# Reworked tail for the last two pairs: pair 30's normalisation moved to GPSIMD and ScalarE, and the final gate product issued in two column groups

A Trainium2 kernel in raw Bass, reviewed for correctness before it was run.

## The reference

~~~python
import numpy as np
import jax
import jax.numpy as jnp
def _softmax(x, axis=-1):
    return jax.nn.softmax(x, axis=axis)
def _gelu(x):
    return jax.nn.gelu(x, approximate=True)
def _silu(x):
    return jax.nn.silu(x)
def _sigmoid(x):
    return jax.nn.sigmoid(x)
def _layernorm(x, axis=-1, eps=1e-05):
    m = jnp.mean(x, axis=axis, keepdims=True)
    v = jnp.var(x, axis=axis, keepdims=True)
    return (x - m) / jnp.sqrt(v + eps)
def _scatter_add(tgt, idx, src, axis=0):
    return tgt.at[idx].add(src)
def _segment_sum(src, seg, n):
    return jax.ops.segment_sum(src, seg, n)
kernel_name = 'mk_adj_seq_d1_adj_r2_39fcec'
def setup_inputs(seed: int=0):
    np.random.seed(seed)
    _w = jnp.asarray
    def _rec_inputs():
        import jax
        import jax.numpy as jnp
        _gk = jax.random.key(seed)
        x = 0.0003765 + 1 * jax.random.normal(jax.random.fold_in(_gk, 1), (64, 128, 256), jnp.float32)
        _w = (1.0 + jnp.arange(128, dtype=jnp.float32)) ** (-0.5)
        _w = _w / _w.mean()
        _pij = jnp.clip(0.0625 * _w[:, None] * _w[None, :], 0.0, 1.0)
        _a = jax.random.uniform(jax.random.fold_in(_gk, 2), (64, 128, 128)) < _pij
        adj = _a.astype(jnp.int32)
        return (x, adj)
    x, adj = _rec_inputs()
    def _L0_gnn_setup():
        import jax, jax.numpy as jnp
        import numpy as np
        B, N, H, D = (8, 512, 256, 4)
        EPS = 1e-08
        LN_EPS = 1e-05
        def _linear(x, W, b):
            return x @ W.T + b
        key = jax.random.key(seed)
        ks = jax.random.split(key, 20)
        inp = {'adj': jax.random.randint(ks[0], (B, N, N), 0, D + 1, dtype=jnp.int32), 'relative_pos': jax.random.randint(ks[1], (B, N, N), 0, 16, dtype=jnp.int32), 'hid': jax.random.normal(ks[2], (B, N, H), dtype=jnp.float32), 'Wd': jax.random.normal(ks[3], (H, D * H), dtype=jnp.float32) * (1.0 / np.sqrt(D * H)), 'bd': jnp.zeros((H,), jnp.float32)}
        s = 1.0 / np.sqrt(H)
        for i, nm in enumerate(['ri', 'rh', 'zi', 'zh', 'ni', 'nh']):
            inp['W' + nm] = jax.random.normal(ks[4 + i], (H, H), dtype=jnp.float32) * s
            inp['b' + nm] = jnp.zeros((H,), jnp.float32)
        inp['gamma'] = jnp.ones((H,), jnp.float32)
        inp['beta'] = jnp.zeros((H,), jnp.float32)
        return inp
    _L0_gnn_all = _L0_gnn_setup()
    _L0_gnn_in = {k: v for k, v in _L0_gnn_all.items() if k in ('Wd', 'bd', 'Wri', 'bri', 'Wrh', 'brh', 'Wzi', 'bzi', 'Wzh', 'bzh', 'Wni', 'bni', 'Wnh', 'bnh', 'gamma', 'beta')}
    del _L0_gnn_all
    return {'x': x, 'adj': adj, 'L0_gnn_Wd': _L0_gnn_in['Wd'], 'L0_gnn_bd': _L0_gnn_in['bd'], 'L0_gnn_Wri': _L0_gnn_in['Wri'], 'L0_gnn_bri': _L0_gnn_in['bri'], 'L0_gnn_Wrh': _L0_gnn_in['Wrh'], 'L0_gnn_brh': _L0_gnn_in['brh'], 'L0_gnn_Wzi': _L0_gnn_in['Wzi'], 'L0_gnn_bzi': _L0_gnn_in['bzi'], 'L0_gnn_Wzh': _L0_gnn_in['Wzh'], 'L0_gnn_bzh': _L0_gnn_in['bzh'], 'L0_gnn_Wni': _L0_gnn_in['Wni'], 'L0_gnn_bni': _L0_gnn_in['bni'], 'L0_gnn_Wnh': _L0_gnn_in['Wnh'], 'L0_gnn_bnh': _L0_gnn_in['bnh'], 'L0_gnn_gamma': _L0_gnn_in['gamma'], 'L0_gnn_beta': _L0_gnn_in['beta']}
def reference(x, adj, L0_gnn_Wd, L0_gnn_bd, L0_gnn_Wri, L0_gnn_bri, L0_gnn_Wrh, L0_gnn_brh, L0_gnn_Wzi, L0_gnn_bzi, L0_gnn_Wzh, L0_gnn_bzh, L0_gnn_Wni, L0_gnn_bni, L0_gnn_Wnh, L0_gnn_bnh, L0_gnn_gamma, L0_gnn_beta):
    import jax
    import jax.numpy as jnp
    def _L0_gnn_ref(adj, relative_pos, hid, Wd, bd, Wri, bri, Wrh, brh, Wzi, bzi, Wzh, bzh, Wni, bni, Wnh, bnh, gamma, beta):
        import jax, jax.numpy as jnp
        import numpy as np
        B, N, H, D = (8, 512, 256, 4)
        EPS = 1e-08
        LN_EPS = 1e-05
        def _linear(x, W, b):
            return x @ W.T + b
        dt = hid.dtype
        labels = jnp.arange(1, D + 1, dtype=adj.dtype)
        mask = (adj[None] == labels[:, None, None, None]).astype(dt)
        weight = mask / (jnp.sum(mask, axis=-1, keepdims=True) + EPS)
        agg = jnp.einsum('dbmn,bnh->bmdh', weight, hid).reshape(hid.shape[0], hid.shape[1], D * H)
        out = jax.nn.relu(_linear(agg, Wd, bd))
        r = jax.nn.sigmoid(_linear(out, Wri, bri) + _linear(hid, Wrh, brh))
        z = jax.nn.sigmoid(_linear(out, Wzi, bzi) + _linear(hid, Wzh, bzh))
        n = jnp.tanh(_linear(out, Wni, bni) + r * _linear(hid, Wnh, bnh))
        out = (1.0 - z) * n + z * hid
        mu = jnp.mean(out, axis=-1, keepdims=True)
        var = jnp.var(out, axis=-1, keepdims=True)
        return (out - mu) / jnp.sqrt(var + LN_EPS) * gamma + beta
    x = _L0_gnn_ref(adj, adj, x, L0_gnn_Wd, L0_gnn_bd, L0_gnn_Wri, L0_gnn_bri, L0_gnn_Wrh, L0_gnn_brh, L0_gnn_Wzi, L0_gnn_bzi, L0_gnn_Wzh, L0_gnn_bzh, L0_gnn_Wni, L0_gnn_bni, L0_gnn_Wnh, L0_gnn_bnh, L0_gnn_gamma, L0_gnn_beta)
    return x
_drawn_inputs = setup_inputs
def setup_inputs(seed=0):
    import zlib
    import numpy as np
    out = dict(_drawn_inputs(seed))
    spreads = {'L0_gnn_bd': (0.0, 0.1),
     'L0_gnn_bri': (0.0, 0.66),
     'L0_gnn_brh': (0.0, 0.615),
     'L0_gnn_bzi': (0.0, 0.1),
     'L0_gnn_bzh': (0.0, 0.1),
     'L0_gnn_bni': (0.0, 0.1),
     'L0_gnn_bnh': (0.0, 0.1),
     'L0_gnn_gamma': (1.0, 0.2),
     'L0_gnn_beta': (0.0, 0.1)}
    factors = {'L0_gnn_Wri': 2.797}
    for name, (base, spread) in spreads.items():
        noise = np.random.default_rng([zlib.crc32(name.encode()), seed]).standard_normal(out[name].shape)
        drawn = base * np.exp(spread * noise) if base else spread * noise
        out[name] = jnp.asarray(drawn.astype(out[name].dtype))
    for name, factor in factors.items():
        out[name] = (out[name] * factor).astype(out[name].dtype)
    return out
~~~

## The kernel before

This version passed the check below.

Parts that the change does not touch are left out, as marked.

~~~python
import concourse.bass as bass
from concourse import mybir
from contextlib import ExitStack
GRAPHS, N, H, D = 64, 128, 256, 4
EPS, LN_EPS = 1e-8, 1e-5
HC = H // 128
PAIRS = GRAPHS // 2
LAG_GATES = 2
LAG_MIX = LAG_GATES + 1
LAG_NORM = LAG_MIX + 1
STEPS = PAIRS + LAG_NORM
XRING = 4
BODY = XRING
HEAD = 2
YS = 4
YPAIRS = PAIRS - YS
FIRST = 6
ROUNDS = 6
LAST = FIRST + ROUNDS * BODY
ODD, EVEN = 1, 0
GATE = 3 * 128
A21, A22, A11, A12, S1, S3, S2, S4 = range(8)
B11, B21, B22, T1, T2, T3, T4, B12 = range(8)
WBLOCKS = 8
PLAIN = 3
ASKED = (B11, B21, B12, B22, T1, T2, T3, T4)
PLAIN_BLOCKS = ASKED[:4]
SUMS = ASKED[4:]
def gnn_kernel(nc, x, xT, adjT, wdT, wgT, bd, vectors, out):
    f32, f32r, bf16, i32 = mybir.dt.float32, mybir.dt.float32r, mybir.dt.bfloat16, mybir.dt.int32
    ALU, ACT = mybir.AluOpType, mybir.ActivationFunctionType
    ctx = ExitStack()
    with ctx:
        def sb(name, shape, dt=f32):
            return ctx.enter_context(nc.sbuf_tensor(name, shape, dt))
        def bank(name):
            return ctx.enter_context(nc.psum_tensor(name, [128, 512], f32))
        def sem(name):
            return ctx.enter_context(nc.semaphore(name))
# ... lines 40 to 79 left out
        wo_f = shared[:, 8 * H + 8 * GATE:8 * H + 16 * GATE].rearrange("p (b f) -> p b f", b=8)
        def later(at, parts):
            return shared[:, at:at + parts * 512]
        u2_sb, u3_sb = later(0, 1), later(512, 1)
        c_sb = later(1024, 4).rearrange("p (g j f) -> p g j f", g=2, j=2)
        rz_sb = later(3072, 2).rearrange("p (g j f) -> p g j f", g=2, j=2)
        pre_n = later(4096, 1)
        n_sb = later(7168, 1)
        u2_y, u3_y = later(7680, 1), later(4608, 1)
        from_n = later(5120, 1)
        z_part = later(5632, 1)
        normed = later(6144, 2).rearrange("p (k g f) -> p k g f", k=2, g=2)
        sides = lambda t: t.rearrange("p (g f) -> p g f", g=2)
        scratch = x_f[:, :, :, :].rearrange("p k b n -> p (k b n)")
        end_rz = scratch[:, 0:1024].rearrange("p (g j f) -> p g j f", g=2, j=2)
        end_pre = sides(scratch[:, 1024:1536])
        end_out = sides(scratch[:, 1536:2048])
        end_rn = out_rows
        end_part = sides(o_sums[:, 0:4, :].rearrange("p b n -> p (b n)"))
        end_stats = sb("end_stats", [128, 2, 6])
        end_mv = sb("end_mv", [128, 2, 2])
        end_ve = sb("end_ve", [128, 2])
        end_rstd = sb("end_rstd", [128, 2])
        half_bias = sb("half_bias", [128, 512])
        more_vec = x_rows[:, 0, :, :].rearrange("p g f -> p (g f)")
        wd_sum_of = {w: x_rows[:, place, :, :].rearrange("p g f -> p (g f)") for w, place in ((T3, 1), (T1, 0), (T2, 0), (T4, 1))}
        y_bank = [bank("y_bank0"), bank("y_bank1")]
        y_alpha, y_gamma = y_bank
        p_bank = bank("p_bank")
        alpha = bank("alpha")
        beta = bank("beta")
        gamma = bank("gamma")
        t_bank = bank("t_bank")
        mix = bank("mix")
        gate_bank = {(ODD, 0): y_bank[0], (ODD, 1): y_bank[1], (EVEN, 0): p_bank, (EVEN, 1): beta}
        first_bank = {(EVEN, 0): alpha, (EVEN, 1): gamma, (ODD, 0): beta, (ODD, 1): mix}
        end_nh = gamma[:, 0:128]
        end_n, end_d, end_mix = sides(alpha[:, :]), sides(gamma[:, :]), (y_bank[0][:, 0:H], t_bank[:, 0:H])
        x_loaded = [sem("x_loaded0"), sem("x_loaded1")]
        adj_loaded = [sem("adj_loaded0"), sem("adj_loaded1")]
        rows_loaded = [sem("rows_loaded0"), sem("rows_loaded1")]
        wd_loaded = [sem(f"wd_loaded{t}") for t in range(2 * HC)]
# ... lines 122 to 224 left out
        end_nh_ready = sem("end_nh_ready")
        end_r_ready = sem("end_r_ready")
        end_z_ready = sem("end_z_ready")
        end_rn_ready = sem("end_rn_ready")
        end_pre_ready = sem("end_pre_ready")
        end_n_ready = sem("end_n_ready")
        end_d_ready = sem("end_d_ready")
        end_part_ready = sem("end_part_ready")
        end_mix_ready = sem("end_mix_ready")
        end_stats_ready = sem("end_stats_ready")
        end_mv_ready = sem("end_mv_ready")
        end_ve_ready = sem("end_ve_ready")
        end_rstd_ready = sem("end_rstd_ready")
        end_centred = sem("end_centred")
        end_ready = [sem("end_ready0"), sem("end_ready1")]
        late_r_ready = sem("late_r_ready")
        late_scaled = sem("late_scaled")
        late_ready = sem("late_ready")
        result_ready = sem("result_ready")
        def run_steps(eng, plain_step, step):
            for i in range(HEAD, FIRST):
                (plain_step if i < YS else step)(i, lambda n, k=1: n)
            with eng.Fori(0, ROUNDS) as rnd:
                for i in range(FIRST, FIRST + BODY):
                    step(i, lambda n, k=1: rnd * (BODY * k) + n)
            for i in range(LAST, PAIRS):
                step(i, lambda n, k=1: n)
        def has_pair(k):
            return 0 <= k < PAIRS
        def half(b):
            return slice(b * 512, (b + 1) * 512)
        def split_lo(dst, full, hi):
            return dst, full, hi.bitcast(f32), ALU.subtract
        def wd_block(w):
            if w in (T1, T2, T3):
                return wdt_hi[:, w - T1, :], wdt_lo[:, w - T1, :]
            c, b = {B11: (0, 0), B21: (1, 0), B22: (1, 1), T4: (0, 1)}[w]
# ... lines 262 to 269 left out
        def _(sp):
# ... lines 271 to 278 left out
            load_x(1, 1)
            def load_gates(part, dst, signal):
                src = wgT[part].rearrange("p (b f) -> p b f", b=4)
                sp.dma_start(dst[:, 0:PLAIN, :], src[:, 0:PLAIN, :]).then_inc(signal, 16)
                sp.dma_start(dst[:, B12, :], src[:, PLAIN, :]).then_inc(signal, 16)
            load_gates(0, wx_f, wx_loaded)
            load_adj(1, 1)
# ... lines 286 to 288 left out
            load_gates(1, wo_f, wo_loaded)
            sp.dma_start(vec_rows[:, :], vectors[0:4 * H].partition_broadcast(128)).then_inc(vec_loaded, 16)
            sp.dma_start(half_bias[:, :], vectors[4 * H:6 * H].partition_broadcast(128)).then_inc(vec_loaded, 16)
            sp.dma_start(more_vec[:, :], vectors[6 * H:8 * H].partition_broadcast(128)).then_inc(vec_loaded, 16)
# ... lines 293 to 347 left out
        def _(pe):
# ... lines 349 to 562 left out
            def fast_step(i, up):
# ... lines 564 to 625 left out
                pe.wait_ge(yl21_ready, up(n))
                pe.wait_ge(yl22_ready, up(n))
                p_products(i, 0, False)
                pe.wait_ge(u2_ready, up(q))
# ... lines 630 to 633 left out
            def tail():
                q, last, slot = PAIRS - 2, PAIRS - 1, (PAIRS - 1) % XRING
                def product(dst, left, w, k=q):
                    three_passes(dst[:, 0:GATE], x_hi[:, k % XRING, left, :], x_lo[:, k % XRING, left, :],
                                 wx_hi[:, w, :], wx_lo[:, w, :])
                    return three_passes(dst[:, 128:512], o_hi[:, k % 2, left - 1, :], o_lo[:, k % 2, left - 1, :],
                                        wo_hi[:, w, :], wo_lo[:, w, :])
                def from_x(key):
                    pe.wait_ge(seeded[key], 1)
                    return plain_x(gate_bank[key], key, slot)
                def from_o(key):
                    plain_o(gate_bank[key], key, last % 2).then_inc(gates_done[key], 1)
                pe.wait_ge(u3_ready, q - 1)
                product(alpha, A22, T4, q - 1).then_inc(p4_done, 1)
                pe.wait_ge(yl11_ready, YPAIRS)
                pe.wait_ge(yl12_ready, YPAIRS)
                pe.wait_ge(out_ready, 2 * PAIRS - 1)
                p_products(last, 1, False)
# ... lines 652 to 665 left out
                product(beta, A12, B21).then_inc(p2_done, 1)
                pe.wait_ge(u2_ready, PAIRS - 2)
                product(alpha, S3, T3).then_inc(p7_done, 1)
                pe.wait_ge(wx_ready, WBLOCKS)
                pe.wait_ge(wo_ready, WBLOCKS)
                from_x((ODD, 0))
                pe.wait_ge(u3_ready, PAIRS - 2)
                product(alpha, A22, T4).then_inc(p4_done, 1)
                pe.wait_ge(c22_ready, PAIRS - 1)
                product(gamma, S4, B22).then_inc(p3_done, 1)
                pe.wait_ge(olo_ready, PAIRS)
                from_o((ODD, 0))
                from_x((ODD, 1))
                from_o((ODD, 1))
                from_x((EVEN, 0))
                from_x((EVEN, 1)).then_inc(x_gates_done, 1)
                from_o((EVEN, 0))
                pe.wait_ge(end_nh_ready, 1)
                from_o((EVEN, 1))
            head()
            run_steps(pe, step, fast_step)
            tail()
        @block.scalar
        def _(act):
            load_wd(act, 1, 0)
            load_wd(act, 1, 1)
            act.wait_ge(ident_zero, 1)
            nc.scalar.activation(warm[:, :], power[:, 0:1], ACT.Sigmoid)
            act.wait_ge(x_loaded[0], 16)
            nc.scalar.activation(x_hi[:, 0, 0:4, :], x_f[:, 0, 0:4, :], ACT.Copy).then_inc(xhi0_ready, 1)
            for b in range(2):
                for c in range(HC):
                    act.wait_ge(wd_loaded[b * HC + c], 16)
                    nc.scalar.activation(wd_hi[:, c, half(b)], wd_f[:, c, half(b)], ACT.Copy)\
                        .then_inc(wd_hi_ready, 1)
            def weights_x(w):
                if w in PLAIN_BLOCKS:
# ... lines 703 to 706 left out
            def weights_o(w):
                if w in PLAIN_BLOCKS:
                    act.wait_ge(wo_loaded, 32)
                else:
                    act.wait_ge(wo_sum, 4)
                nc.scalar.activation(wo_hi[:, w, :], wo_f[:, w, :], ACT.Copy).then_inc(wo_hi_ready, 1)
            def weights_d(w, n):
                act.wait_ge(wdt_sum, n)
                nc.scalar.activation(wd_block(w)[0], wd_sum_of[w], ACT.Copy).then_inc(wdt_hi_ready, 1)
            def head():
                def y_high(k, g, b):
                    act.wait_ge(y_done[b], 2 * k + g + 1)
                    nc.scalar.activation(y_hi[:, g, half(b)], y_bank[b][:, :], ACT.Copy).then_inc(yhi_ready[b], 1)
                def scale(k, g):
                    act.wait_ge(p_first, 2 * k + g + 1)
                    act.wait_ge(ratio_ready, k + 1)
                    for b in range(2):
                        nc.scalar.activation(p_bank[:, b * H:(b + 1) * H], p_bank[:, b * H:(b + 1) * H], ACT.Copy,
                                             scale=ratio[:, k % 2, g, b:b + 1]).then_inc(p_scaled, 1)
                y_high(0, 0, 0)
                act.wait_ge(x_loaded[1], 16)
# ... lines 728 to 747 left out
                nc.scalar.activation(o_hi[:, 0, 0:3, :], t_bank[:, N:4 * N].rearrange("p (b n) -> p b n", b=3), ACT.Relu)\
                    .then_inc(oshi_ready, 1)
                nc.scalar.activation(o_hi[:, 0, 3, :], t_bank[:, 0:N], ACT.Relu).then_inc(ohi_ready, 1)
                scale(1, 0)
                act.wait_ge(ohi_ready, 1)
# ... lines 753 to 755 left out
                act.wait_ge(banks_marked, 1)
                nc.scalar.activation(alpha[:, :], vec_rows[:, 0:512], ACT.Copy).then_inc(alpha_loaded, 1)
                weights_x(B22)
                weights_o(B22)
# ... lines 760 to 962 left out
            def tail():
# ... lines 964 to 972 left out
                def tanh(k):
                    act.wait_ge(pre_ready, k + 1)
                    act.wait_ge(mix_ready, k)
                    nc.scalar.activation(n_sb[:, :], pre_n[:, :], ACT.Tanh).then_inc(tanh_ready, 1)
                def evict(g, src, done, signal, k=last - 1):
                    act.wait_ge(done, k + 1)
                    act.wait_ge(pre_ready, k)
                    act.wait_ge(rz_ready, k)
                    nc.scalar.activation(c_sb[:, g, 0, :], src[:, :], ACT.Copy).then_inc(signal, 1)
                def scale_norm(k):
                    act.wait_ge(scaled_ready, 2 * k + 2)
                    act.wait_ge(rstd_ready, k + 1)
                    act.wait_ge(stored[k % 2], 16 * (k // 2))
                    for g in range(2):
                        nc.scalar.activation(normed[:, k % 2, g, :], mix[:, g * H:(g + 1) * H], ACT.Copy,
                                             scale=rstd[:, g:g + 1]).then_inc(late_scaled, 1)
                def end_gate(key, signal):
                    act.wait_ge(gates_done[key], 1)
                    nc.scalar.activation(end_rz[:, key[0], key[1], :], gate_bank[key][:, 128:GATE], ACT.Sigmoid)\
                        .then_inc(signal, 1)
                def end_tanh(g, n):
                    act.wait_ge(end_pre_ready, n)
# ... lines 995 to 998 left out
                for b in range(2):
                    nc.scalar.activation(p_bank[:, b * H:(b + 1) * H], p_bank[:, b * H:(b + 1) * H], ACT.Copy,
                                         scale=ratio[:, last % 2, 1, b:b + 1]).then_inc(p_scaled, 1)
                act.wait_ge(c21_ready, last - 1)
                nc.scalar.activation(alpha[:, :], vec_rows[:, 0:512], ACT.Copy).then_inc(alpha_loaded, 1)
                act.wait_ge(c12_ready, last - 1)
                nc.scalar.activation(gamma[:, :], bias_step[:, :], ACT.Copy).then_inc(gamma_loaded, 1)
# ... lines 1006 to 1008 left out
                sigmoid(last - 2)
                act.wait_ge(yl21_ready, YPAIRS)
                seed((ODD, 0), vec_rows[:, 0:512])
                act.wait_ge(p6_done, last)
# ... lines 1013 to 1016 left out
                nc.scalar.activation(o_hi[:, last % 2, 0:3, :], t_bank[:, N:4 * N].rearrange("p (b n) -> p b n", b=3),
                                     ACT.Relu)
                nc.scalar.activation(o_hi[:, last % 2, 3, :], t_bank[:, 0:N], ACT.Relu).then_inc(ohi_ready, 1)
                act.wait_ge(ohi_ready, PAIRS)
                nc.scalar.activation(t_bank[:, :], t_bank[:, :], ACT.Relu).then_inc(relu_ready, 1)
# ... lines 1022 to 1034 left out
                for ready in (c11_ready, c21_ready, c22_ready, c12_ready):
                    act.wait_ge(ready, last)
                act.wait_ge(zpart_ready, last - 1)
                act.wait_ge(rn_ready, last - 1)
                nc.scalar.activation(rz_sb[:, :, 0, :], c_sb[:, :, 0, 128:GATE], ACT.Sigmoid).then_inc(late_r_ready, 1)
                nc.scalar.activation(rz_sb[:, :, 1, :], c_sb[:, :, 1, 128:GATE], ACT.Sigmoid).then_inc(rz_ready, 1)
                act.wait_ge(xlo_ready, last - 1)
                end_gate((ODD, 0), end_r_ready)
                end_gate((ODD, 1), end_z_ready)
                tanh(last - 1)
                act.wait_ge(c21_ready, last)
                end_tanh(ODD, 2)
                act.wait_ge(x_gates_done, 1)
                nc.scalar.activation(end_nh, beta[:, 0:128], ACT.Copy).then_inc(end_nh_ready, 1)
                scale_norm(last - 2)
                end_gate((EVEN, 0), end_r_ready)
                end_tanh(EVEN, 4)
                end_gate((EVEN, 1), end_z_ready)
                scale_norm(last - 1)
            head()
            run_steps(act, step, fast_step)
            tail()
        @block.vector
        def _(dve):
            def make_masks(k, place):
                dve.wait_ge(adj_loaded[k % 2], place)
                for d in range(D):
                    nc.vector.tensor_scalar(*label_masks(k, d)).then_inc(masks_ready, 1)
            def weights_sums():
                dve.wait_ge(wx_loaded, 32)
                nc.vector.tensor_tensor(wx_f[:, T1, :], wx_f[:, B12, :], wx_f[:, B11, :], ALU.subtract).then_inc(wx_sum, 1)
                nc.vector.tensor_tensor(wx_f[:, T3, :], wx_f[:, B12, :], wx_f[:, B22, :], ALU.subtract).then_inc(wx_sum, 1)
                dve.wait_ge(wx_sum, 2)
                nc.vector.tensor_tensor(wx_f[:, T2, :], wx_f[:, B22, :], wx_f[:, T1, :], ALU.subtract).then_inc(wx_sum, 1)
                dve.wait_ge(wx_sum, 3)
                nc.vector.tensor_tensor(wx_f[:, T4, :], wx_f[:, B21, :], wx_f[:, T2, :], ALU.subtract).then_inc(wx_sum, 1)
            def weights_x(w):
# ... lines 1072 to 1077 left out
            def head():
# ... lines 1079 to 1096 left out
                def sum_labels(k, g):
# ... lines 1098 to 1100 left out
                    nc.vector.scalar_tensor_tensor(out_rows[:, g, :], p_bank[:, 0:H], rcount[:, k, g, 1:2],
                                                   bd_rows[:, :], ALU.mult, ALU.add).then_inc(half_ready, 1)
                    dve.wait_ge(half_ready, 2 * k + g + 1)
                    nc.vector.scalar_tensor_tensor(out_rows[:, g, :], p_bank[:, H:2 * H], rcount[:, k, g, 3:4],
                                                   out_rows[:, g, :], ALU.mult, ALU.add).then_inc(out_ready, 1)
                dve.wait_ge(xhi0_ready, 1)
                nc.vector.tensor_tensor(*split_lo(x_lo[:, 0, 0:4, :], x_f[:, 0, 0:4, :], x_hi[:, 0, 0:4, :]))\
# ... lines 1108 to 1412 left out
            def tail():
                last = PAIRS - 1
                def centre(k, g):
                    dve.wait_ge(mv_ready, 2 * k + 2)
                    nc.vector.scalar_tensor_tensor(mix[:, g * H:(g + 1) * H], mix[:, g * H:(g + 1) * H],
                                                   mean_var[:, g, 0:1], vec_rows[:, gamma_rows],
                                                   ALU.subtract, ALU.mult).then_inc(scaled_ready, 1)
                def normal(k):
                    dve.wait_ge(rstd_ready, k + 1)
                    dve.wait_ge(stored[k % 2], 16 * (k // 2))
                    for g in range(2):
                        dve.wait_ge(scaled_ready, 2 * k + g + 1)
                        nc.vector.scalar_tensor_tensor(normed[:, k % 2, g, :], mix[:, g * H:(g + 1) * H],
                                                       rstd[:, g:g + 1], vec_rows[:, beta_rows],
                                                       ALU.mult, ALU.add).then_inc(result_ready, 1)
                def hidden(k, place):
                    if k == last - 1:
# ... lines 1430 to 1439 left out
                    nc.vector.tensor_tensor(four(pre_n[:, :]), four(place[:, :]), c_sb[:, :, :, GATE:512], ALU.add)\
                        .then_inc(pre_ready, 1)
                def mixed(k):
                    dve.wait_ge(zpart_ready, k + 1)
                    dve.wait_ge(pre_ready, k + 1)
                    nc.vector.tensor_tensor(mix[:, :], z_part[:, :], n_sb[:, :], ALU.add).then_inc(mix_ready, 1)
                def moments(k):
                    dve.wait_ge(mix_ready, k + 1)
                    dve.wait_ge(mv_ready, 2 * k)
                    for g in range(2):
                        nc.vector.bn_stats(stats[:, g, :], mix[:, g * H:(g + 1) * H]).then_inc(stats_ready[g], 1)
                    for g in range(2):
                        dve.wait_ge(stats_ready[g], k + 1)
                        nc.vector.bn_aggr(mean_var[:, g, :], stats[:, g, :]).then_inc(mv_ready, 1)
                def sum_labels(g):
                    dve.wait_ge(p_done, 2 * last + g + 1)
                    dve.wait_ge(t_done, last)
                    nc.vector.scalar_tensor_tensor(out_rows[:, g, :], p_bank[:, 0:H], rcount[:, last % 2, g, 1:2],
                                                   bd_rows[:, :], ALU.mult, ALU.add).then_inc(half_ready, 1)
                    dve.wait_ge(half_ready, 2 * last + g + 1)
                    nc.vector.scalar_tensor_tensor(out_rows[:, g, :], p_bank[:, H:2 * H], rcount[:, last % 2, g, 3:4],
                                                   out_rows[:, g, :], ALU.mult, ALU.add).then_inc(out_ready, 1)
                def end_hidden(g, j, n, hidden_rows):
                    dve.wait_ge(end_r_ready, n)
                    nc.vector.tensor_tensor(end_rn[:, g, j * 128:(j + 1) * 128], hidden_rows,
                                            end_rz[:, g, 0, j * 128:(j + 1) * 128], ALU.mult).then_inc(end_rn_ready, 1)
                def end_sum(g, j, n):
                    dve.wait_ge(gates_done[g, j], 1)
                    dve.wait_ge(end_rn_ready, n)
                    nc.vector.tensor_tensor(end_pre[:, g, j * 128:(j + 1) * 128], gate_bank[g, j][:, GATE:512],
                                            end_rn[:, g, j * 128:(j + 1) * 128], ALU.add).then_inc(end_pre_ready, 1)
                def end_mixed(g, n):
                    dve.wait_ge(end_n_ready, n)
                    dve.wait_ge(rows_loaded[last % 2], 16 * (last // 2 + 1))
                    nc.vector.tensor_tensor(end_d[:, g, :], x_rows[:, last % 2, g, :], end_n[:, g, :], ALU.subtract)\
                        .then_inc(end_d_ready, 1)
                    dve.wait_ge(end_z_ready, n)
                    dve.wait_ge(end_d_ready, n)
                    nc.vector.tensor_tensor(end_part[:, g, :], end_rz[:, g, 1, :], end_d[:, g, :], ALU.mult)\
                        .then_inc(end_part_ready, 1)
                    dve.wait_ge(end_part_ready, n)
                    nc.vector.tensor_tensor(end_mix[g], end_part[:, g, :], end_n[:, g, :], ALU.add)\
                        .then_inc(end_mix_ready, 1)
                def end_stats_of(g, n):
                    dve.wait_ge(end_mix_ready, n)
                    nc.vector.bn_stats(end_stats[:, g, :], end_mix[g]).then_inc(end_stats_ready, 1)
                def end_mean(g, n):
                    dve.wait_ge(end_stats_ready, n)
                    nc.vector.bn_aggr(end_mv[:, g, :], end_stats[:, g, :]).then_inc(end_mv_ready, 1)
                def end_centre(g, n):
                    dve.wait_ge(end_mv_ready, n)
                    nc.vector.scalar_tensor_tensor(end_mix[g], end_mix[g], end_mv[:, g, 0:1],
                                                   vec_rows[:, gamma_rows], ALU.subtract, ALU.mult).then_inc(end_centred, 1)
                def end_normal(g, n):
                    dve.wait_ge(end_centred, n)
                    dve.wait_ge(end_rstd_ready, n)
                    nc.vector.scalar_tensor_tensor(end_out[:, g, :], end_mix[g], end_rstd[:, g:g + 1],
                                                   vec_rows[:, beta_rows], ALU.mult, ALU.add).then_inc(end_ready[g], 1)
                mixed(last - 3)
                moments(last - 3)
# ... lines 1500 to 1504 left out
                sum_labels(1)
                dve.wait_ge(y12_ready, YPAIRS)
                hidden(last - 2, y_bank[1])
                normal(last - 3)
# ... lines 1509 to 1519 left out
                mixed(last - 2)
                dve.wait_ge(p3_done, last)
                dve.wait_ge(u2_ready, last - 1)
                nc.vector.tensor_tensor(c_sb[:, ODD, 1, :], gamma[:, :], u2_sb[:, :], ALU.add).then_inc(c12_ready, 1)
                moments(last - 2)
                dve.wait_ge(c12_ready, last)
                hidden(last - 1, gamma)
                dve.wait_ge(t_done, PAIRS)
                end_hidden(ODD, 0, 1, y_bank[0][:, 0:128])
                end_sum(ODD, 0, 1)
                dve.wait_ge(end_z_ready, 1)
                end_hidden(ODD, 1, 1, y_bank[1][:, 0:128])
                end_sum(ODD, 1, 2)
                centre(last - 2, 0)
                centre(last - 2, 1)
                dve.wait_ge(oslo_ready, last - 1)
                dve.wait_ge(end_nh_ready, 1)
                end_mixed(ODD, 1)
                dve.wait_ge(late_scaled, 2)
                mixed(last - 1)
                end_stats_of(ODD, 1)
                moments(last - 1)
                end_hidden(EVEN, 0, 2, p_bank[:, 0:128])
                end_sum(EVEN, 0, 3)
                end_hidden(EVEN, 1, 2, end_nh)
                end_sum(EVEN, 1, 4)
                end_mean(ODD, 1)
                end_centre(ODD, 1)
                centre(last - 1, 0)
                centre(last - 1, 1)
                end_mixed(EVEN, 2)
                end_stats_of(EVEN, 2)
                end_mean(EVEN, 2)
                end_centre(EVEN, 2)
                end_normal(ODD, 1)
                end_normal(EVEN, 2)
            head()
            run_steps(dve, step, fast_step)
            tail()
        @block.gpsimd
        def _(pool):
            nc.gpsimd.memset(zeros_bf[:, :], 0.0).then_inc(zeros_ready, 1)
            nc.gpsimd.memset(power[:, :], -0.5).then_inc(ident_zero, 1)
            nc.gpsimd.memset(ident[:, :], 0.0).then_inc(ident_zero, 1)
            load_wd(pool, 0, 1)
            nc.gpsimd.memset(ones_bf[:, :], 1.0)
            nc.gpsimd.memset(ln_eps[:, :], LN_EPS)
            pool.wait_ge(ident_zero, 2)
# ... lines 1568 to 1584 left out
            def weights_o(w):
                pool.wait_ge(wo_hi_ready, ASKED.index(w) + 1)
                nc.gpsimd.tensor_tensor(*split_lo(wo_lo[:, w, :], wo_f[:, w, :], wo_hi[:, w, :])).then_inc(wo_ready, 1)
            def wd_sum(dst, minuend, subtrahend):
                nc.gpsimd.tensor_tensor(dst, minuend, subtrahend, ALU.subtract).then_inc(wdt_sum, 1)
            f_block = {B11: wd_f[:, 0, half(0)], B21: wd_f[:, 1, half(0)], B12: wd_f[:, 0, half(1)], B22: wd_f[:, 1, half(1)]}
            def head():
# ... lines 1592 to 1615 left out
            def step(i, up):
# ... lines 1617 to 1665 left out
                if has_pair(m):
                    pool.wait_ge(mv_ready, up(2 * m + 2, 2))
                    nc.gpsimd.tensor_tensor(var_eps[:, :], mean_var[:, :, 1], ln_eps[:, :], ALU.add)\
                        .then_inc(ve_ready, 1)
                    if m >= 1:
                        pool.wait_ge(result_ready, up(2 * m, 2))
                    pool.wait_ge(ve_ready, up(m + 1))
                    nc.gpsimd.tensor_tensor(rstd[:, :], var_eps[:, :], power[:, :], ALU.pow).then_inc(rstd_ready, 1)
            def fast_step(i, up):
                m, j, n = i - LAG_MIX, i - LAG_NORM, i - YS + 1
                if n == 1:
                    sum_blocks(i + 1, up, 16 * ((i + 1) // 2 + 1))
                if n >= 2:
                    pool.wait_ge(mv_ready, up(2 * j + 2, 2))
                    nc.gpsimd.tensor_tensor(var_eps[:, :], mean_var[:, :, 1], ln_eps[:, :], ALU.add).then_inc(ve_ready, 1)
                    pool.wait_ge(result_ready, up(2 * j, 2))
                    pool.wait_ge(ve_ready, up(j + 1))
                    nc.gpsimd.tensor_tensor(rstd[:, :], var_eps[:, :], power[:, :], ALU.pow).then_inc(rstd_ready, 1)
                    pool.wait_ge(oshi_ready, up(i - 1))
                    pool.wait_ge(p3_done, up(i - 3))
# ... lines 1686 to 1693 left out
                nc.gpsimd.tensor_tensor(*split_lo(y_lo[:, EVEN, half(1)], u3_y[:, :], y_hi[:, EVEN, half(1)]))\
                    .then_inc(yl22_ready, 1)
                if has_pair(i + 2):
                    sum_blocks(i + 2, up, up(16 * ((i + 2) // 2 + 1), 8))
                pool.wait_ge(tanh_ready, up(m + 1))
                pool.wait_ge(rows_loaded[m % 2], up(16 * (m // 2 + 1), 8))
                pool.wait_ge(zpart_ready, up(m))
                nc.gpsimd.tensor_tensor(from_n[:, :], x_rows[:, m % 2, :, :].rearrange("p g f -> p (g f)"), n_sb[:, :],
                                        ALU.subtract).then_inc(from_ready, 1)
                pool.wait_ge(from_ready, up(m + 1))
                pool.wait_ge(mix_ready, up(m))
                nc.gpsimd.tensor_tensor(z_part[:, :].rearrange("p (g f) -> p g f", g=2), rz_sb[:, :, 1, :],
                                        from_n[:, :].rearrange("p (g f) -> p g f", g=2), ALU.mult).then_inc(zpart_ready, 1)
                pool.wait_ge(yh12_ready, up(n))
                nc.gpsimd.tensor_tensor(*split_lo(y_lo[:, ODD, half(1)], u2_y[:, :], y_hi[:, ODD, half(1)]))\
                    .then_inc(yl12_ready, 1)
            def tail():
                last = PAIRS - 1
                def mixing(m):
                    pool.wait_ge(tanh_ready, m + 1)
                    pool.wait_ge(rows_loaded[m % 2], 16 * (m // 2 + 1))
                    pool.wait_ge(zpart_ready, m)
                    nc.gpsimd.tensor_tensor(from_n[:, :], x_rows[:, m % 2, :, :].rearrange("p g f -> p (g f)"), n_sb[:, :],
                                            ALU.subtract).then_inc(from_ready, 1)
                    pool.wait_ge(from_ready, m + 1)
                    pool.wait_ge(mix_ready, m)
                    nc.gpsimd.tensor_tensor(z_part[:, :].rearrange("p (g f) -> p g f", g=2), rz_sb[:, :, 1, :],
                                            from_n[:, :].rearrange("p (g f) -> p g f", g=2), ALU.mult)\
                        .then_inc(zpart_ready, 1)
                def root(m):
                    pool.wait_ge(mv_ready, 2 * m + 2)
                    nc.gpsimd.tensor_tensor(var_eps[:, :], mean_var[:, :, 1], ln_eps[:, :], ALU.add).then_inc(ve_ready, 1)
                    pool.wait_ge(ve_ready, m + 1)
                    nc.gpsimd.tensor_tensor(rstd[:, :], var_eps[:, :], power[:, :], ALU.pow).then_inc(rstd_ready, 1)
                def end_root(g, n):
                    pool.wait_ge(end_mv_ready, n)
                    nc.gpsimd.tensor_tensor(end_ve[:, g:g + 1], end_mv[:, g, 1:2], ln_eps[:, 0:1], ALU.add)                        .then_inc(end_ve_ready, 1)
                    pool.wait_ge(end_ve_ready, n)
                    nc.gpsimd.tensor_tensor(end_rstd[:, g:g + 1], end_ve[:, g:g + 1], power[:, 0:1], ALU.pow)                        .then_inc(end_rstd_ready, 1)
                def add_beta(m, n):
                    pool.wait_ge(late_scaled, 2 * n)
                    nc.gpsimd.tensor_tensor(normed[:, m % 2, :, :], normed[:, m % 2, :, :],
                                            vec_rows[:, beta_rows].unsqueeze(1).broadcast_to([128, 2, H]), ALU.add)\
                        .then_inc(late_ready, 1)
                root(last - 3)
                pool.wait_ge(oshi_ready, last)
                pool.wait_ge(p3_done, last - 2)
                nc.gpsimd.tensor_tensor(*split_lo(o_lo[:, (last - 1) % 2, 3:7, :], o_sums[:, 1:5, :],
                                                  o_hi[:, (last - 1) % 2, 3:7, :])).then_inc(oslo_ready, 1)
                mixing(last - 2)
                pool.wait_ge(result_ready, 2 * (last - 2))
                root(last - 2)
                mixing(last - 1)
                pool.wait_ge(mix_ready, last)
                add_beta(last - 2, 1)
                root(last - 1)
                end_root(ODD, 1)
                add_beta(last - 1, 2)
                end_root(EVEN, 2)
            head()
            run_steps(pool, step, fast_step)
            tail()
def kernel(x, adj, L0_gnn_Wd, L0_gnn_bd, L0_gnn_Wri, L0_gnn_bri, L0_gnn_Wrh, L0_gnn_brh, L0_gnn_Wzi, L0_gnn_bzi,
           L0_gnn_Wzh, L0_gnn_bzh, L0_gnn_Wni, L0_gnn_bni, L0_gnn_Wnh, L0_gnn_bnh, L0_gnn_gamma, L0_gnn_beta):
    import numpy as np
    import concourse.bacc as bacc
    from concourse.bass_utils import run_bass_kernel_spmd
    def chunk(w, c):
        return np.asarray(w).T[c * 128:(c + 1) * 128]
    def gate_blocks(gates, n, gate_first):
        blocks = []
        for c, side in ((0, 0), (1, 0), (1, 1), (0, 1)):
            parts = [chunk(n, c)[:, side * 128:(side + 1) * 128], chunk(gates[side], c)]
            blocks.append(np.concatenate(parts[::-1] if gate_first else parts, axis=1))
        return np.concatenate(blocks, axis=1)
    xT = np.asarray(x).reshape(PAIRS, 2, N, HC, 128).transpose(0, 4, 1, 3, 2).reshape(PAIRS, 128, 2 * HC * N)
    adjT = np.asarray(adj).reshape(PAIRS, 2, N, N).transpose(0, 3, 1, 2).reshape(PAIRS, N, 2 * N)
# ... lines 1771 to 1785 left out
    args = [nc.dram_tensor(f"in_{n}", a.shape, mybir.dt.from_np(a.dtype), kind="ExternalInput").ap()
            for n, a in arrays.items()]
    args.append(nc.dram_tensor("out", (PAIRS, N, 2 * H), mybir.dt.float32, kind="ExternalOutput").ap())
# ... lines 1789 to 1792 left out
~~~

## The change

The change shortens the drain at the end of the kernel, where VectorE carries most of the serial work. The mixed rows of the second-to-last pair are now summed by GPSIMD into SBUF. ScalarE normalises them with one `Identity` activation per graph using `rstd` as scale and `shift = -mean * rstd` as bias, and GPSIMD applies gamma and beta. TensorE issues the candidate columns of its last output product first and signals them on `last_n_done`, so VectorE can form the last pre-activation and ScalarE can start the tanh while the z columns are still being multiplied.

~~~diff
--- before.py
+++ after.py
@@ -94,13 +94,15 @@
         end_rz = scratch[:, 0:1024].rearrange("p (g j f) -> p g j f", g=2, j=2)
         end_pre = sides(scratch[:, 1024:1536])
         end_out = sides(scratch[:, 1536:2048])
         end_rn = out_rows
+        late_rows = sides(later(4608, 1))
         end_part = sides(o_sums[:, 0:4, :].rearrange("p b n -> p (b n)"))
         end_stats = sb("end_stats", [128, 2, 6])
         end_mv = sb("end_mv", [128, 2, 2])
         end_ve = sb("end_ve", [128, 2])
         end_rstd = sb("end_rstd", [128, 2])
+        shift = sb("shift", [128, 2])
         half_bias = sb("half_bias", [128, 512])
         more_vec = x_rows[:, 0, :, :].rearrange("p g f -> p (g f)")
         wd_sum_of = {w: x_rows[:, place, :, :].rearrange("p g f -> p (g f)") for w, place in ((T3, 1), (T1, 0), (T2, 0), (T4, 1))}
         y_bank = [bank("y_bank0"), bank("y_bank1")]
@@ -239,8 +241,11 @@
         end_ready = [sem("end_ready0"), sem("end_ready1")]
         late_r_ready = sem("late_r_ready")
         late_scaled = sem("late_scaled")
         late_ready = sem("late_ready")
+        shift_ready = sem("shift_ready")
+        late_gamma = sem("late_gamma")
+        last_n_done = sem("last_n_done")
         result_ready = sem("result_ready")
         def run_steps(eng, plain_step, step):
             for i in range(HEAD, FIRST):
                 (plain_step if i < YS else step)(i, lambda n, k=1: n)
@@ -680,9 +685,15 @@
                 from_x((EVEN, 0))
                 from_x((EVEN, 1)).then_inc(x_gates_done, 1)
                 from_o((EVEN, 0))
                 pe.wait_ge(end_nh_ready, 1)
-                from_o((EVEN, 1))
+                dst = gate_bank[EVEN, 1]
+                for cols, signal in ((slice(256, GATE), last_n_done), (slice(0, 256), gates_done[EVEN, 1])):
+                    for left, w in inner[EVEN, 1]:
+                        at = o_place[left]
+                        done = three_passes(dst[:, 128 + cols.start:128 + cols.stop], o_hi[:, last % 2, at, :],
+                                            o_lo[:, last % 2, at, :], wo_hi[:, w, cols], wo_lo[:, w, cols])
+                    done.then_inc(signal, 1)
             head()
             run_steps(pe, step, fast_step)
             tail()
         @block.scalar
@@ -1049,9 +1060,13 @@
                 scale_norm(last - 2)
                 end_gate((EVEN, 0), end_r_ready)
                 end_tanh(EVEN, 4)
                 end_gate((EVEN, 1), end_z_ready)
-                scale_norm(last - 1)
+                act.wait_ge(shift_ready, 1)
+                act.wait_ge(stored[(last - 1) % 2], 16 * ((last - 1) // 2))
+                for g in range(2):
+                    nc.scalar.activation(normed[:, (last - 1) % 2, g, :], late_rows[:, g, :], ACT.Identity,
+                                         bias=shift[:, g:g + 1], scale=rstd[:, g:g + 1]).then_inc(late_scaled, 1)
             head()
             run_steps(act, step, fast_step)
             tail()
         @block.vector
@@ -1463,9 +1478,9 @@
                     dve.wait_ge(end_r_ready, n)
                     nc.vector.tensor_tensor(end_rn[:, g, j * 128:(j + 1) * 128], hidden_rows,
                                             end_rz[:, g, 0, j * 128:(j + 1) * 128], ALU.mult).then_inc(end_rn_ready, 1)
                 def end_sum(g, j, n):
-                    dve.wait_ge(gates_done[g, j], 1)
+                    dve.wait_ge(last_n_done if (g, j) == (EVEN, 1) else gates_done[g, j], 1)
                     dve.wait_ge(end_rn_ready, n)
                     nc.vector.tensor_tensor(end_pre[:, g, j * 128:(j + 1) * 128], gate_bank[g, j][:, GATE:512],
                                             end_rn[:, g, j * 128:(j + 1) * 128], ALU.add).then_inc(end_pre_ready, 1)
                 def end_mixed(g, n):
@@ -1534,20 +1549,24 @@
                 centre(last - 2, 1)
                 dve.wait_ge(oslo_ready, last - 1)
                 dve.wait_ge(end_nh_ready, 1)
                 end_mixed(ODD, 1)
-                dve.wait_ge(late_scaled, 2)
-                mixed(last - 1)
                 end_stats_of(ODD, 1)
-                moments(last - 1)
                 end_hidden(EVEN, 0, 2, p_bank[:, 0:128])
                 end_sum(EVEN, 0, 3)
                 end_hidden(EVEN, 1, 2, end_nh)
-                end_sum(EVEN, 1, 4)
                 end_mean(ODD, 1)
                 end_centre(ODD, 1)
-                centre(last - 1, 0)
-                centre(last - 1, 1)
+                dve.wait_ge(mix_ready, last)
+                for g in range(2):
+                    nc.vector.bn_stats(stats[:, g, :], late_rows[:, g, :]).then_inc(stats_ready[g], 1)
+                for g in range(2):
+                    dve.wait_ge(stats_ready[g], last)
+                    nc.vector.bn_aggr(mean_var[:, g, :], stats[:, g, :]).then_inc(mv_ready, 1)
+                end_sum(EVEN, 1, 4)
+                dve.wait_ge(rstd_ready, last)
+                nc.vector.scalar_tensor_tensor(shift[:, :], mean_var[:, :, 0], -1.0, rstd[:, :], ALU.mult, ALU.mult)\
+                    .then_inc(shift_ready, 1)
                 end_mixed(EVEN, 2)
                 end_stats_of(EVEN, 2)
                 end_mean(EVEN, 2)
                 end_centre(EVEN, 2)
@@ -1743,14 +1762,22 @@
                 mixing(last - 2)
                 pool.wait_ge(result_ready, 2 * (last - 2))
                 root(last - 2)
                 mixing(last - 1)
-                pool.wait_ge(mix_ready, last)
+                pool.wait_ge(zpart_ready, last)
+                pool.wait_ge(yl22_ready, YPAIRS)
+                nc.gpsimd.tensor_tensor(late_rows, z_part[:, :].rearrange("p (g f) -> p g f", g=2),
+                                        n_sb[:, :].rearrange("p (g f) -> p g f", g=2), ALU.add).then_inc(mix_ready, 1)
                 add_beta(last - 2, 1)
                 root(last - 1)
                 end_root(ODD, 1)
+                pool.wait_ge(late_scaled, 4)
+                nc.gpsimd.tensor_tensor(normed[:, (last - 1) % 2, :, :], normed[:, (last - 1) % 2, :, :],
+                                        vec_rows[:, gamma_rows].unsqueeze(1).broadcast_to([128, 2, H]), ALU.mult)\
+                    .then_inc(late_gamma, 1)
+                end_root(EVEN, 2)
+                pool.wait_ge(late_gamma, 1)
                 add_beta(last - 1, 2)
-                end_root(EVEN, 2)
             head()
             run_steps(pool, step, fast_step)
             tail()
 def kernel(x, adj, L0_gnn_Wd, L0_gnn_bd, L0_gnn_Wri, L0_gnn_bri, L0_gnn_Wrh, L0_gnn_brh, L0_gnn_Wzi, L0_gnn_bzi,
~~~

## The check

The check is the build for the chip, then a run in the instruction-level simulator with its race detector on. The run must end, and the outputs must be finite and agree with the reference within bounds. The ways it can end:

A. it passes
B. a data race: two accesses to the same memory (SBUF, PSUM or DRAM) that nothing orders, a PSUM bank conflict among them
C. a semaphore race: a wait that different increments can meet, or an increment or clear that is not ordered with a wait and can change what the wait sees
D. deadlock or hang: instructions wait on each other for ever, whether the build finds the cycle, the simulator stops, or the run times out
E. NaN or inf turns up in an output or on the way
F. wrong values: finite, but they differ from the reference by more than the check allows
G. a read of memory that was never written or still holds another tile's data, or an access out of bounds
H. the build refuses the kernel: no space, an operand or instruction that the hardware rules do not allow, or a check of the builder such as low-precision accumulation
I. the chip stops the program with an error

## The review, before the run

Here `last` is 31, so the reworked pair `last - 1` is 30 and uses `normed` slot 0.

**Split product on `gate_bank[EVEN, 1]` (the `beta` bank).** The wo blocks are gate first, so columns 256:384 hold n and 0:256 hold the gate. `dst[:, 128 + cols.start:128 + cols.stop]` sends them to 384:512 and 128:384, the same places as before. `end_sum` reads `[:, GATE:512]`, which is exactly the first group, so the data it reads is complete at `last_n_done`.

The bank is a different matter. After the `last_n_done` increment, PE goes straight on to the second group and writes `beta[:, 128:384]`. VectorE waits only for `last_n_done if (g, j) == (EVEN, 1)` and `end_rn_ready`, then reads `beta[:, 384:512]`. PE has no later wait on VectorE. VectorE does not wait for `gates_done[EVEN, 1]`; the first path to that signal is `end_z_ready` 2, inside the later `end_mixed(EVEN, 2)`. The read and the second group's writes are therefore unordered. They share one 2 KiB bank and all four quadrants. The Trainium skill's PSUM page says a TensorE write beside a VectorE read of one bank and quadrant is a collision even at disjoint columns.

The old code guards this kind of pair on purpose. ScalarE copies `beta[:, 0:128]` into `end_nh`, and PE does `pe.wait_ge(end_nh_ready, 1)` before writing `beta[:, 128:512]`. Those columns are disjoint, so only the bank explains the wait. Likewise `dve.wait_ge(end_nh_ready, 1)` precedes a write to `gamma[:, 256:512]` while ScalarE writes `gamma[:, 0:128]`. Formerly `end_sum(EVEN, 1, 4)` waited for `gates_done`, after all PE writes. The new overlap is what the split is for.

**ScalarE on `beta`.** `end_gate(EVEN, 1)` follows `end_tanh(EVEN, 4)`, which needs `end_pre_ready` 4. That comes after VectorE's read, so this pair is ordered.

**`late_rows` (shared 4608:5120).** It aliases `u3_y`. GPSIMD waits for `yl22_ready` at `YPAIRS`, the end of the last visible read of `u3_y`. `z_part` is ordered by `zpart_ready` 31 and `n_sb` by `tanh_ready`. VectorE reads after `mix_ready` 31; ScalarE reads after `shift_ready`, which follows it.

**`mix_ready` with two producers.** VectorE brings it to 30 in `mixed(last - 2)`. GPSIMD's `mixing(last - 1)` waits for 30 before GPSIMD adds the 31st, so no increment can stand in for another.

**`stats` and `mean_var` reuse.** `centre(last - 2)` already waited for `mv_ready` 60. GPSIMD's `root(last - 2)` finished reading `mean_var` before its `mix_ready` increment. VectorE's own earlier reads complete before the end-row waits that follow them. Counts end at `stats_ready` 31, `mv_ready` 62 and `rstd_ready` 31.

**`rstd` and `shift`.** `root(last - 1)` follows `add_beta(last - 2, 1)`, which waits for `late_scaled` 2, so ScalarE has finished with the old `rstd`. The wait on `rstd_ready` 31 also covers `bn_aggr` through `mv_ready` 62.

**`normed` slot 0.** ScalarE waits for `stored[0]` at 240, which is fifteen stores. `late_scaled` goes 2 to 4, `late_gamma` separates the two in-place GPSIMD passes, and `late_ready` reaches 2.

**Deadlock.** VectorE needs `mix_ready` 31, which depends on `tanh(last - 1)` and earlier work. `rstd_ready` 31 needs `bn_aggr`, already issued. `end_n_ready` 2 needs `end_sum`, already issued. No cycle was found.

**Numerics.** `(x * rstd - mean * rstd) * gamma + beta` matches the reference; fp32 with unit-scale rows loses nothing that matters.

**Build.** One [128, 2] tensor and three semaphores are added. `inner`, `o_place` and `gamma_rows` sit in parts not shown, but their use fits the layout.

Least trusted: `end_sum(EVEN, 1, 4)` reading `beta` while PE still fills it.

A 19%, B 70%, C 2%, D 2%, E 1%, F 2%, G 1%, H 2%, I 1%.

Forecast: B.

## The result

The version failed with a data race.

~~~text
PsumBankConflict: PSUM bank conflict (core 0): DVE READ(beta) and the earlier PE WRITE(beta) both use PSUM bank 4, partitions 0-31, and nothing orders them: the earlier instruction is PE instruction #2957 and engine DVE is only synchronized with PE instructions through #2951. Two engines may not access one 2048-byte PSUM bank within the same 32-partition quadrant at the same time, reads included and whether or not their bytes overlap (here partitions 0-127 on PE and 0-127 on DVE): the bank is one single-ported RAM per partition and the hardware does not arbitrate. On trn2 the NEFF runs to completion and NRT reports TRAINIUM_NC_ERROR_TYPE_PSUM_COLLISION (NRT_EXEC_COMPLETED_WITH_ERR, code 1004), a colliding read can return corrupted data and a colliding Activation or DVE write is mostly dropped; measured for every pairing of a PE write, an Activation read or write and a DVE read or write in one block, clean across quadrants and across banks. Order the two with a semaphore wait, or put them on different banks. (neuron-cc's scheduler fences such pairs, in a pass concourse does not run; Tile serializes the accesses to each PSUM bank.)
Prior Instruction I-1797 :  PE Matmult out=[dt.float32@beta_set+128:[[512, 128], [1, 256]]] in=[dt.float32r@wo_lo_set+768:[[3072, 128], [1, 256]], dt.float32r@o_hi_set+896:[[1792, 128], [1, 128]]] start_tensor_calc=False stop_tensor_calc=False tile_size=(128, 128) tile_position=(0, 0)  update:S[gates_done_01]++1
Current Instruction I-3759 : DVE TensorTensor wait:S[end_rn_ready]>=4 out=[dt.float32@x_f_set+1152:[[2048, 128], [1, 128]]] in=[dt.float32@beta_set+384:[[512, 128], [1, 128]], dt.float32@out_rows_set+128:[[512, 128], [1, 128]]] op=AluOpType.add  update:S[end_pre_ready]++1
~~~

## The repair

A later version passed the same check. Against the failing version:

~~~diff
--- before.py
+++ after.py
@@ -238,19 +238,18 @@
         end_ve_ready = sem("end_ve_ready")
         end_rstd_ready = sem("end_rstd_ready")
         end_centred = sem("end_centred")
         end_ready = [sem("end_ready0"), sem("end_ready1")]
         late_r_ready = sem("late_r_ready")
         late_scaled = sem("late_scaled")
         late_ready = sem("late_ready")
         shift_ready = sem("shift_ready")
         late_gamma = sem("late_gamma")
-        last_n_done = sem("last_n_done")
         result_ready = sem("result_ready")
         def run_steps(eng, plain_step, step):
             for i in range(HEAD, FIRST):
                 (plain_step if i < YS else step)(i, lambda n, k=1: n)
             with eng.Fori(0, ROUNDS) as rnd:
                 for i in range(FIRST, FIRST + BODY):
                     step(i, lambda n, k=1: rnd * (BODY * k) + n)
             for i in range(LAST, PAIRS):
                 step(i, lambda n, k=1: n)
@@ -680,25 +679,19 @@
                 product(gamma, S4, B22).then_inc(p3_done, 1)
                 pe.wait_ge(olo_ready, PAIRS)
                 from_o((ODD, 0))
                 from_x((ODD, 1))
                 from_o((ODD, 1))
                 from_x((EVEN, 0))
                 from_x((EVEN, 1)).then_inc(x_gates_done, 1)
                 from_o((EVEN, 0))
                 pe.wait_ge(end_nh_ready, 1)
-                dst = gate_bank[EVEN, 1]
-                for cols, signal in ((slice(256, GATE), last_n_done), (slice(0, 256), gates_done[EVEN, 1])):
-                    for left, w in inner[EVEN, 1]:
-                        at = o_place[left]
-                        done = three_passes(dst[:, 128 + cols.start:128 + cols.stop], o_hi[:, last % 2, at, :],
-                                            o_lo[:, last % 2, at, :], wo_hi[:, w, cols], wo_lo[:, w, cols])
-                    done.then_inc(signal, 1)
+                from_o((EVEN, 1))
             head()
             run_steps(pe, step, fast_step)
             tail()
         @block.scalar
         def _(act):
             load_wd(act, 1, 0)
             load_wd(act, 1, 1)
             act.wait_ge(ident_zero, 1)
             nc.scalar.activation(warm[:, :], power[:, 0:1], ACT.Sigmoid)
@@ -1473,19 +1466,19 @@
                                                    bd_rows[:, :], ALU.mult, ALU.add).then_inc(half_ready, 1)
                     dve.wait_ge(half_ready, 2 * last + g + 1)
                     nc.vector.scalar_tensor_tensor(out_rows[:, g, :], p_bank[:, H:2 * H], rcount[:, last % 2, g, 3:4],
                                                    out_rows[:, g, :], ALU.mult, ALU.add).then_inc(out_ready, 1)
                 def end_hidden(g, j, n, hidden_rows):
                     dve.wait_ge(end_r_ready, n)
                     nc.vector.tensor_tensor(end_rn[:, g, j * 128:(j + 1) * 128], hidden_rows,
                                             end_rz[:, g, 0, j * 128:(j + 1) * 128], ALU.mult).then_inc(end_rn_ready, 1)
                 def end_sum(g, j, n):
-                    dve.wait_ge(last_n_done if (g, j) == (EVEN, 1) else gates_done[g, j], 1)
+                    dve.wait_ge(gates_done[g, j], 1)
                     dve.wait_ge(end_rn_ready, n)
                     nc.vector.tensor_tensor(end_pre[:, g, j * 128:(j + 1) * 128], gate_bank[g, j][:, GATE:512],
                                             end_rn[:, g, j * 128:(j + 1) * 128], ALU.add).then_inc(end_pre_ready, 1)
                 def end_mixed(g, n):
                     dve.wait_ge(end_n_ready, n)
                     dve.wait_ge(rows_loaded[last % 2], 16 * (last // 2 + 1))
                     nc.vector.tensor_tensor(end_d[:, g, :], x_rows[:, last % 2, g, :], end_n[:, g, :], ALU.subtract)\
                         .then_inc(end_d_ready, 1)
                     dve.wait_ge(end_z_ready, n)
~~~

## Which parts matter

Each of these was run through the same check:

- only the part of the repair at lines 689 to 695 (from `dst = gate_bank[EVEN, 1]`) of the failing version: deadlocked ("DeadlockException: Deadlock detected! / simulate(): machine quiescent with 10 timeline(s) still parked — deadlock: /   core 0 I-257: parked on SemWait { wait: SyncWait { sync_type: semaphore, id: 242, ant_name: Some("late_ready"), wait_mode: sem_ge_imm, wait_value: Some(2), wait_reg: None }, receive_overhead_ns: 0 }")
- only the part of the repair at lines 1482 to 1482 (from `dve.wait_ge(last_n_done if (g, j) == (EVEN, 1) else gates_done[g, j], `) of the failing version: passed the check

## Why

**The fault.** The new PE code sends the last product into `gate_bank[EVEN, 1]`, the bank `beta`, in two column groups. The first group, `slice(256, GATE)`, writes `beta[:, 384:512]` and ends with an increment of `last_n_done`. The second, `slice(0, 256)`, follows with no wait, writes `beta[:, 128:384]` and ends with an increment of `gates_done[EVEN, 1]`.

VectorE's `end_sum(EVEN, 1, 4)` was changed to wait on the first signal: `last_n_done if (g, j) == (EVEN, 1) else gates_done[g, j]`. It then reads `gate_bank[g, j][:, GATE:512]`. The words it reads are complete, but PE may still be writing the same bank on the same partitions. PSUM ordering goes by bank and 32-partition quadrant, so disjoint columns do not separate the two.

**How the message comes about.**
- The DVE instruction reads `beta_set+384` and writes `x_f_set+1152`. `end_pre` starts at 1024 in that scratch, and 128 more gives g = EVEN, j = 1, so this is `end_sum(EVEN, 1, 4)`.
- The PE instruction writes 256 columns from `beta_set+128` and updates `gates_done_01`. It is the last matmul of the second group.
- DVE is synchronized through PE #2951 and the conflict is with #2957, six instructions later. Six fits a second group of two products of three passes each, with #2951 carrying `last_n_done`. The length of `inner[EVEN, 1]` is in a part left out, so that reading is an inference.

VectorE's earlier waits give no order with the second group. Its first path to `gates_done[EVEN, 1]` is `end_z_ready` in `end_mixed(EVEN, 2)`, which comes later in its code.

**The repair.** Line 1482, which goes back to `dve.wait_ge(gates_done[g, j], 1)`, is the whole cure: run alone, it passed. With it the read starts only after the last PE write to `beta`, since that matmul carries the increment and PE's stream for this block ends there. This is a real ordering between the two accesses, not a way of quieting the checker.

Restoring `from_o((EVEN, 1))` on PE is not needed for correctness. In the run with line 1482 alone the split stayed, with `last_n_done` incremented and waited on by nobody. With the wait on the whole bank, the split no longer lets VectorE start early. Dropping it and the semaphore declaration is tidying.

**The PE part alone deadlocked.** It removes the only increment of `last_n_done`.
- In VectorE's code, `end_sum(EVEN, 1, 4)` stands before the instruction that increments `shift_ready`.
- In ScalarE's code, `end_tanh(EVEN, 4)` and `act.wait_ge(shift_ready, 1)` stand before the last two `late_scaled` increments.
- In GPSIMD's code, `pool.wait_ge(late_scaled, 4)` stands before `add_beta(last - 1, 2)`.

VectorE therefore waits for a signal that nobody sends, ScalarE waits for VectorE, and GPSIMD waits for ScalarE. `late_ready` stays at 1, and the instruction parked on the value 2 never goes. Its own line is not shown.

**Not involved.** `late_rows`, `shift`, `late_gamma` and the move of pair 30's normalisation are unchanged in the repaired version, which passed.

**Not settled.** No run shows whether the two accesses would overlap in time on a chip. Nor does any run show a version that keeps the early read with the two groups in different banks (not run).

## On a chip

Yes, if the two accesses meet in time: the Trainium skill's PSUM page says hardware does not arbitrate between a TensorE write and a VectorE read in one bank and quadrant, that the run then ends with status 1004, and that the colliding read mostly returns wrong data, disjoint columns included. Here that could corrupt the candidate pre-activations of the last pair's EVEN graph in columns 128 to 255. Whether the second group is still writing when VectorE arrives is a matter of timing that nothing shown measures.

## The review in hindsight

The review named the right letter and the right pair of accesses.

The deciding step was to separate the data from the bank. It found the columns complete at `last_n_done`, then asked what PE does next and found that it "goes straight on to the second group". It looked for any other order and found that the first path to `gates_done[EVEN, 1]` lies in the later `end_mixed(EVEN, 2)`.

It also took evidence from the old code. `pe.wait_ge(end_nh_ready, 1)` guards columns 0:128 against a write to 128:512, which disjoint columns alone would not call for and the shared bank explains.

The other suspicions it closed with counts, such as `mix_ready` 30 then 31 and `stored[0]` at 240, agree with the passing run that changed line 1482 alone.

## What to carry to other kernels

When a matmul group is split so that a reader can start on the first columns, check which bank the remaining columns go to. Each VectorE or ScalarE access to a PSUM bank must be ordered with the TensorE writes to the same bank and quadrant, those issued after the awaited signal as well as those before it. Here a wait on the last group's signal gave that order; the old code gives it the other way round, with TensorE waiting on `end_nh_ready` before it writes `beta` again. When undoing such a split, move the producer's signal and the consumer's wait together: here, removing the increment while its wait remained deadlocked the kernel.
